# A change to a kernel

A Trainium2 kernel in raw Bass. Each change is traced through the code before it is run; then its result is given, and at the end why.

## The inputs

From the reference program:

~~~python
kernel_name = 'mk_pixart_seq_d1_seqx_r2_87c654'
~~~

The reference program's inputs, by name, type and shape:

~~~text
x: float32 [16, 224, 512]
cond_1024: float32 [16, 512]
ctx_1024: float32 [16, 750, 512]
L0_xcond_W_mod: float32 [512, 3072]
L0_xcond_b_mod: float32 [3072]
L0_xcond_W_qkv: float32 [512, 1536]
L0_xcond_b_qkv: float32 [1536]
L0_xcond_W_proj: float32 [512, 512]
L0_xcond_b_proj: float32 [512]
L0_xcond_W_qc: float32 [512, 512]
L0_xcond_b_qc: float32 [512]
L0_xcond_W_kvc: float32 [512, 1024]
L0_xcond_b_kvc: float32 [1024]
L0_xcond_W_cproj: float32 [512, 512]
L0_xcond_b_cproj: float32 [512]
L0_xcond_W_mlp1: float32 [512, 2048]
L0_xcond_b_mlp1: float32 [2048]
L0_xcond_W_mlp2: float32 [2048, 512]
L0_xcond_b_mlp2: float32 [512]
~~~

## The kernel

This version passes the check below. Parts that the changes do not touch are left out, as marked.

~~~python
from contextlib import ExitStack
import concourse.bass as bass
from concourse import mybir
ALU = mybir.AluOpType
ACT = mybir.ActivationFunctionType
F32 = mybir.dt.float32
F32R = mybir.dt.float32r
AX_X = mybir.AxisListType.X
P = 128
B, N, H = 16, 224, 512
S = 750
NH, HD = 16, 32
MLP = 4 * H
KC = H // P
HPG = P // HD
QT, QN = 2, N // 2
ST, SN = 6, S // 6
SHALF = (4 * SN, 2 * SN)
TERMS = 3
# ... lines 20 to 23 left out
class Batch:
    def __init__(self, c, i=0):
        self.c, self.i = c, i
        self.par = c % 2
    def plus(self, d):
        return Batch(self.c + d, self.i)
    def index(self):
        return self.i * 2 + self.c
    def n(self, per, k):
        return self.i * (2 * per) + (self.c * per + k)
    def pair(self, per, k=0):
        return self.i * per + ((self.c // 2) * per + k)
def wait(eng, sem, value):
    if not (isinstance(value, int) and value <= 0):
        eng.wait_ge(sem, value)
def product(pe, out, lhs, rhs, first, last):
    pe.matmul(out, lhs[0], rhs[1], start=first, stop=False)
    pe.matmul(out, lhs[1], rhs[0], start=False, stop=False)
    return pe.matmul(out, lhs[0], rhs[0], start=False, stop=last)
def alloc(nc, ctx, phase):
    def sb(name, shape, dt=F32):
        return ctx.enter_context(nc.sbuf_tensor(f"{phase}_{name}", shape, dt))
    def ps(name, shape=(P, 512)):
        return ctx.enter_context(nc.psum_tensor(f"{phase}_{name}", list(shape), F32))
    sems = []
    def sem(name):
        sems.append(nc.alloc_semaphore(f"{phase}_{name}"))
        return sems[-1]
# ... lines 52 to 58 left out
        sb, ps, sem = alloc(nc, ctx, "constants")
# ... lines 60 to 70 left out
def condition_phase(nc, cond_t, w_mod, b_mod, gates, mod_t, ident, parts, columns):
    NM = 6 * H
    with ExitStack() as ctx:
        sb, ps, sem = alloc(nc, ctx, "condition")
        c_in = sb("c_in", [P, KC, B])
# ... lines 76 to 92 left out
        high_done, low_done, columns_in = sem("high_done"), sem("low_done"), sem("columns_in")
# ... lines 94 to 141 left out
        def _(pe):
# ... lines 143 to 149 left out
            for n, m in enumerate((SHIFT_A, SCALE_A, SHIFT_M, SCALE_M)):
                for k in range(KC):
                    at = (n * KC + k) * B
# ... lines 153 to 161 left out
def load_phase(nc, phase, parts, columns):
    with ExitStack() as ctx:
        sb, ps, sem = alloc(nc, ctx, f"{phase}_load")
        stage = [sb(f"stage{s}", [P, MLP]) for s in range(RING)]
        w_in = [sem(f"w_in{s}") for s in range(RING)]
        high_done, low_done, columns_in = sem("high_done"), sem("low_done"), sem("columns_in")
        views = split_views(parts, stage)
        block = ctx.enter_context(nc.Block())
        @block.sync
        def _(sp):
            for t, (src, st, _, _, _) in enumerate(views):
                wait(sp, low_done, t - RING + 1)
                sp.dma_start(st, src).then_inc(w_in[t % RING], 16)
            for dst, src in columns:
                sp.dma_start(dst, src).then_inc(columns_in, 16)
            sp.wait_ge(columns_in, 16 * len(columns))
        @block.scalar
        def _(act):
            for t, (_, st, hi, _, f) in enumerate(views):
                act.wait_ge(w_in[t % RING], 16 * (t // RING + 1))
                act.activation(hi, st, ACT.Identity, scale=f).then_inc(high_done, 1)
        @block.vector
        def _(dve):
            for t, (_, st, hi, lo, f) in enumerate(views):
# ... lines 186 to 195 stand in the diff
        bqc = sb("bqc", [P, KC])
        bproj = sb("bproj", [QN, H])
        x_in = sb("x_in", [QN, QT, H])
        condition_phase(nc, cond_t, w_mod, b_mod, gates, mod_t, ident,
                        [(w_qkv[:, 0:H], wqkv[0][:, :, 0:H], wqkv[1][:, :, 0:H], SCALE),
# ... lines 201 to 204 left out
        mod_t = mod_t[:, 0:2 * KC]
        ROWS = TERMS * HD + 2
# ... lines 207 to 210 left out
        xT = [sb(f"xT_{s}", [P, KC, N], F32R) for s in "hl"]
        yT = [sb(f"yT_{s}", [P, KC, N], F32R) for s in "hl"]
        oT = [sb(f"oT_{s}", [P, KC, N], F32R) for s in "hl"]
        nat = [sb(f"nat_{s}", [P, KC, N], F32R) for s in "hl"]
        natq = [sb(f"natq_{s}", [P, KC, N], F32R) for s in "hl"]
        kst = sb("kst", [ROWS, 2, HPG, KC, N], F32R)
        qst = sb("qst", [ROWS, 2, HPG, KC, N], F32R)
        vt = sb("vt", [QN, 2, QT, H])
# ... lines 219 to 228 left out
        turn = sb("turn", [1, 1])
        mv1, mv2 = sb("mv1", [QN, QT, 2]), sb("mv2", [QN, QT, 2])
# ... lines 231 to 236 stand in the diff
        tx_ps = ps("tx_ps")
        or_ps = ps("or_ps")
# ... lines 239 to 243 left out
        k_ps, k_h, k_l = sem("k_ps"), sem("k_h"), sem("k_l")
        q_ps, q_h, q_l = sem("q_ps"), sem("q_h"), sem("q_l")
        c_ps, c_h, c_l = sem("c_ps"), sem("c_h"), sem("c_l")
        v_ps, v_done = sem("v_ps"), sem("v_done")
# ... lines 248 to 250 left out
        turned, exped, p_summed, constant = (sem(s) for s in ("turned", "exped", "p_summed", "constant"))
        pv_done, sum_ps, inverted, o_done = (sem(s) for s in ("pv_done", "sum_ps", "inverted", "o_done"))
        oT_h, oT_l = sem("oT_h"), sem("oT_l")
        proj_ps, proj_done, gated, summed, x1_out = (sem(s) for s in ("proj_ps", "proj_done", "gated", "summed", "x1_out"))
# ... lines 255 to 260 stand in the diff
        FILL = [[("c", 1, 1), ("k", 0, 0)], [("k", 0, 1)], [("k", 1, 0)], [("k", 1, 1), ("ty", 0, 0)],
                [("q", 0, 0), ("ty", 1, 0)], [("q", 0, 1), ("q", 1, 0)], [("q", 1, 1)], [("v", 0, 0)],
# ... lines 263 to 271 left out
        def bank_free(b, kind, c):
            mine = [f for f in BANKS if f[1] == c]
            at = [f[0] for f in mine].index(kind)
# ... lines 275 to 301 left out
        def _(sp):
# ... lines 303 to 305 left out
            def stack(b, low_done, src, dst, sems, terms):
                sp.wait_ge(low_done, b.n(2, 2))
                wait(sp, turned, b.n(NH, -NH))
                for j in range(HPG):
                    for r in range(TERMS):
                        sp.dma_start(dst[HD * r:HD * r + HD, b.par, j].bitcast(F32),
                                     src[terms[r]][HD * j:HD * j + HD].bitcast(F32)).then_inc(sems[b.par], 16)
            def place_maxima(b, g):
                sp.wait_ge(m_row, b.n(KC, g + 1))
                sp.dma_start(qst[TERMS * HD:ROWS, b.par, :, g].bitcast(F32), mrow[:].bitcast(F32)).then_inc(m_in, 16)
            def load_res(b):
# ... lines 317 to 319 left out
                sp.dma_start(gate[:], gates[0, b.c:b.c + 1].broadcast_to([QN, H])).then_inc(gate_loaded, 16)
            def store_x1(b):
                for t in range(QT):
                    sp.wait_ge(summed, b.n(2, t + 1))
                    sp.dma_start(x1[b.c, t * QN:(t + 1) * QN], y[:, t]).then_inc(x1_out, 16)
            def store_qc(b):
# ... lines 326 to 331 stand in the diff
                    load_x(b.plus(2))
                if b.c > 2:
# ... lines 334 to 339 stand in the diff
                    place_maxima(b, 1)
                if prv:
# ... lines 342 to 354 left out
            sp.wait_ge(x1_out, 32 * B)
            sp.wait_ge(qc_out, 32 * B)
        @block.tensor
        def _(pe):
            def trans(src, c, ready, b, done):
                pe.wait_ge(ready, b.n(2, 2))
                for k in range(2):
                    for t in range(QT):
                        at = k * N + t * QN
                        last = pe.transpose(tx_ps[:, at:at + QN], src[:, t, (2 * c + k) * P:(2 * c + k + 1) * P], ident[0:QN, 0:QN])
                last.then_inc(done, 1)
            def channels(c, m, w, first_chunk, src, done, halves=None):
                at = (first_chunk + m) * P
# ... lines 368 to 500 left out
        def _(dve):
            def stats(b, src, ready, value, st, mv, s_stats, s_mv):
                for t in range(QT):
                    wait(dve, ready, value(t))
                    last = dve.bn_stats(st[:, t], src[:, t])
                last.then_inc(s_stats, 1)
                dve.wait_ge(s_stats, b.n(1, 1))
                dve.memset(turn[:], 0.0)
                for t in range(QT):
                    last = dve.bn_aggr(mv[:, t], st[:, t])
                last.then_inc(s_mv, 1)
            def neg_mean(b, mv, rs, nm, s_rstd, s_nmr):
                dve.wait_ge(s_rstd, b.n(1, 1))
                dve.scalar_tensor_tensor(out=nm[:], in0=mv[:, :, 0], scalar=-1.0, in1=rs[:], op0=ALU.mult, op1=ALU.mult).then_inc(s_nmr, 1)
# ... lines 515 to 523 left out
            def lows(b, c, high, low, bias, first_chunk, dst):
                dve.wait_ge(high, b.n(2, c + 1))
# ... lines 526 to 529 left out
                last.then_inc(low, 1)
            def add_bias(b, t):
                dve.wait_ge(proj_ps, b.n(2, t + 1))
                wait(dve, x1_out, b.n(32, 0))
                dve.tensor_tensor(y[:, t], pj_ps[t][0:QN, :], bproj[:], ALU.add).then_inc(proj_done, 1)
            def low_o(b, g):
                dve.wait_ge(oT_h, b.n(KC, g + 1))
                dve.scalar_tensor_tensor(out=oT[1][:, g], in0=ou[:], scalar=bqkv[:, 2 * KC + g:2 * KC + g + 1],
                                         in1=oT[0][:, g].bitcast(F32), op0=ALU.add, op1=ALU.subtract).then_inc(oT_l, 1)
            def low_y(b, c):
# ... lines 540 to 545 stand in the diff
                dve.tensor_reduce(nmax[:, g % 2, :, j], sc_ps[h % 2][0:QN, 0:QT * N].rearrange("p (t k) -> p t k", t=QT), AX_X, ALU.max,
                                  negate=True).then_inc(maxed, 1)
            def split_maxima(b, g):
# ... lines 549 to 552 left out
                dve.tensor_tensor(nsplit[:, g % 2, :, 1], nmax[:, g % 2], nsplit[:, g % 2, :, 0].bitcast(F32), ALU.subtract).then_inc(m_l, 1)
# ... lines 554 to 573 left out
            def body(b, att, nxt, prv, old):
                z, y2, far_b = b.plus(-1), b.plus(-2), b.plus(2)
                for h in range(NH):
# ... lines 577 to 596 left out
                    if far(b) and h == 6:
                        stats(far_b, x_in, x_loaded, lambda t: far_b.n(16, 0), st1, mv1, stats1, mvs1)
                    if far(b) and h == 8:
                        neg_mean(far_b, mv1, rs1, nm1, rstd1, nmr1)
                    if prv and h == 15:
# ... lines 602 to 607 stand in the diff
            a = Batch(0)
            stats(a, x_in, x_loaded, lambda t: 0, st1, mv1, stats1, mvs1)
            neg_mean(a, mv1, rs1, nm1, rstd1, nmr1)
# ... lines 611 to 613 left out
            for h in range(NH):
# ... lines 615 to 620 left out
                if h == 8:
                    neg_mean(a.plus(1), mv1, rs1, nm1, rstd1, nmr1)
            row_max(a, 0)
            bodies(body)
        @block.scalar
        def _(act):
# ... lines 627 to 632 stand in the diff
                act.copy(xT[0][:, 2 * c:2 * c + 2], xv[:, 2 * c:2 * c + 2]).then_inc(xT_h, 1)
            def highs(b, c, ready, high, bias, first_chunk, dst):
                act.wait_ge(ready, b.n(2, c + 1))
                for m in range(2):
                    last = act.activation(dst[0][:, 2 * c + m], pj_ps[c][:, m * N:(m + 1) * N], ACT.Identity,
                                          bias=bias[:, first_chunk + m:first_chunk + m + 1])
                last.then_inc(high, 1)
            def copy_v(b, t):
                act.wait_ge(v_ps, b.n(2, t + 1))
                wait(act, pv_done, b.n(KC, -KC))
                act.copy(vt[:, b.par, t], pj_ps[t][0:QN, :]).then_inc(v_done, 1)
# ... lines 644 to 676 left out
            def body(b, att, nxt, prv, old):
                z, y2 = b.plus(-1), b.plus(-2)
                for h in range(NH):
# ... lines 680 to 691 left out
                    if far(b) and h in (9, 10):
# ... lines 693 to 698 stand in the diff
                apply_ln(a, t, x_in, x_in, rs1, nm1, nmr1, xhat1)
            for c in range(2):
                high_x(a, c)
            start = Batch(-1)
# ... lines 703 to 711 left out
        def _(pool):
            def rstd(b, mv, ve, rs, s_mv, s_ve, s_rstd):
# ... lines 714 to 717 left out
            def low_x(b, c):
                at = slice(2 * c, 2 * c + 2)
                pool.wait_ge(xT_h, b.n(2, c + 1))
                pool.tensor_tensor(xT[1][:, at], xv[:, at], xT[0][:, at].bitcast(F32), ALU.subtract).then_inc(xT_l, 1)
                pool.wait_ge(xT_l, b.n(2, c + 1))
            def sum_p(b, h):
# ... lines 724 to 727 left out
                pool.tensor_tensor(psum[:, j], prT[:, j, 0], prT[:, j, 1], ALU.add).then_inc(p_summed, 1)
            def residual(b, t):
# ... lines 730 to 733 left out
                wait(pool, summed, b.n(2, t))
# ... lines 735 to 740 stand in the diff
                a, z, y2, far_b = b.plus(1), b.plus(-1), b.plus(-2), b.plus(2)
                for h in range(NH):
                    if h == 0 and old:
                        after_sums(b, -1)
                        rstd(y2, mv2, ve2, rs2, mvs2, vareps2, rstd2)
                        pool.wait_ge(rstd2, y2.n(1, 1))
                    for o, l in late(b, h, att, prv):
                        sum_p(o, l)
# ... lines 749 to 754 stand in the diff
                        pool.wait_ge(rstd1, far_b.n(1, 1))
                    if h in (12, 13) and prv:
                        after_sums(b, h)
# ... lines 758 to 763 left out
            pool.memset(ones[:], 1.0).then_inc(constant, 1)
            pool.wait_ge(constant, 1)
            pool.memset(kst[TERMS * HD:ROWS].bitcast(F32), 1.0).then_inc(constant, 1)
            pool.wait_ge(constant, 2)
            rstd(a.plus(1), mv1, ve1, rs1, mvs1, vareps1, rstd1)
            pool.wait_ge(rstd1, 2)
# ... lines 770 to 784 stand in the diff
        cT = [sb(f"cT_{s}", [P, KC, S], F32R) for s in "hl"]
        vt = sb("vt", [SN, 2, ST, H])
        prT = sb("prT", [SN, HPG + 1, ST, N])
# ... lines 788 to 796 left out
        turn = sb("turn", [1, 1])
        mv = sb("mv", [SN, ST, 2])
        ve, rs, nm = sb("ve", [SN, ST]), sb("rs", [SN, ST]), sb("nm", [SN, ST])
        sc_ps = [ps(f"sc_ps{i}", (P, 1024)) for i in range(QT)]
        tr_ps = [ps(f"tr_ps{i}") for i in range(2)]
        pj_ps = ps("pj_ps")
        or_ps = ps("or_ps")
# ... lines 804 to 809 stand in the diff
        k_ps, k_h, k_l = sem("k_ps"), sem("k_h"), sem("k_l")
        v_ps, v_done = sem("v_ps"), sem("v_done")
# ... lines 812 to 815 left out
        st_ps, exped, pre_summed, p_summed, constant = (sem(s) for s in ("st_ps", "exped", "pre_summed", "p_summed", "constant"))
# ... lines 817 to 821 left out
        FILL = [[("k", 0, 0)], [("k", 0, 1)], [("k", 1, 0)], [("k", 1, 1)],
                [], [("k", 2, 0)], [("k", 2, 1)], [("v", 0)],
# ... lines 824 to 829 stand in the diff
            for c in range(B + 1):
                body(Batch(c), c < B, c < B - 1, c > 0)
        def far(b):
            return not (isinstance(b.i, int) and b.c > B - 3)
        def exists(b, kind):
            at = 2 if not isinstance(b.i, int) else b.c
            return {"k": at < B - 1, "v": at < B - 1, "c": at < B - 2}[kind]
        OF = {"k": 1, "v": 1, "c": 2}
        def fill_at(b, h, kinds):
            return [(f, b) for f in FILL[h] if f[0] in kinds and exists(b, f[0])]
        def bank_free(b, fill):
            before = [(b.plus(-1), f) for f in ORDER if exists(b.plus(-1) if isinstance(b.i, int) else b, f[0])]
            before += [(b, f) for f in ORDER[:ORDER.index(fill)] if exists(b, f[0])]
            o, (kind, *where) = before[-1]
            o = o.plus(OF[kind])
# ... lines 845 to 850 stand in the diff
        def tile_at(h):
            return [f[1] for f in FILL[h % NH] if f[0] == "c"]
        def bank(h, c):
            return tr_ps[(3 * h + c + sum(len(tile_at(i)) for i in range(h))) % 2]
# ... lines 855 to 868 left out
        def _(sp):
# ... lines 870 to 875 left out
            def load_q(b, g):
                wait(sp, st_ps, b.n(3 * NH, 3 * HPG * (g + 1) - 3 * NH))
                for r, s in enumerate((0, 0, 1)):
                    src = qc[bass.ds(b.index(), 1), s, g * P:(g + 1) * P].rearrange("a (j d) t -> d (a j) t", d=HD)
                    sp.dma_start(qst[HD * r:HD * r + HD, g].bitcast(F32), src).then_inc(q_stacked[g], 16)
            def stack_k(b, g):
                sp.wait_ge(k_l, b.n(2 * KC, 2 * g + 2))
                wait(sp, st_ps, b.n(3 * NH, 3 * HPG * (g + 1) - 3 * NH))
                for j in range(HPG):
                    for r, s in enumerate((0, 1, 0)):
                        sp.dma_start(kst[HD * r:HD * r + HD, g, j].bitcast(F32),
                                     nat[s][HD * j:HD * j + HD, g].bitcast(F32)).then_inc(k_stacked[g], 16)
            def place_maxima(b, g):
                sp.wait_ge(m_row, b.n(QT * KC, QT * (g + 1)))
                sp.dma_start(qst[TERMS * HD:ROWS, g].bitcast(F32), mrow[:].bitcast(F32)).then_inc(m_in, 16)
            def body(b, att, nxt, prv):
                a = b.plus(1)
                for g in (2, 3, 0, 1):
# ... lines 894 to 901 left out
                    for t in {0: (0, 1, 2), 1: (5,), 2: (), 3: ()}[g] if more(b) else ():
# ... lines 903 to 946 stand in the diff
                if t == 0:
                    pe.wait_ge(m_l, b.n(KC, g + 1))
                pe.wait_ge(maxed, b.n(NH * QT, (HPG * g + HPG - 1) * QT + t + 1))
                pe.transpose(sc_ps[t][0:2 * HPG, M0:M0 + QN], nsplit[:, g % 2, t].rearrange("p s j -> p (s j)").bitcast(F32),
                             ident[0:QN, 0:QN]).then_inc(m_ps, 1)
            def score(b, h, t):
                g, j = h // HPG, h % HPG
                if j == 0 and t == 0:
# ... lines 955 to 960 stand in the diff
                    last = pe.matmul(sc_ps[t][0:QN, SC0 + c0:SC0 + c0 + cn], qst[0:TERMS * HD, g, j, t * QN:(t + 1) * QN],
                                     kst[0:TERMS * HD, g, j, c0:c0 + cn], start=True, stop=True)
# ... lines 963 to 968 stand in the diff
                before = tile_at(step - 1)
                wait(pe, exped, b.n(3 * NH, 3 * h + (1 if c == 2 else 0 if before or c == 1 else -1)))
                prev = body_b.plus(-1) if step == 0 else body_b
                if before and c == 1 and (not isinstance(prev.i, int) or exists(prev, "c")):
                    pe.wait_ge(cT_l, prev.plus(OF["c"]).n(ST, before[0] + 1))
# ... lines 974 to 978 left out
            def pv(b, g):
                pe.wait_ge(exped, b.n(3 * NH, 3 * HPG * (g + 1)))
                if g == 0:
                    pe.wait_ge(v_done, b.n(ST, ST))
# ... lines 983 to 995 left out
            def body(b, att, nxt, prv):
                a = b.plus(1)
                for h in range(NH):
# ... lines 999 to 1011 left out
                    for o, g in late_group(b, h - 1, att, prv):
# ... lines 1013 to 1024 stand in the diff
        @block.vector
        def _(dve):
            def stats(b, t):
                wait(dve, c_loaded[t], b.n(16, 0))
# ... lines 1029 to 1063 stand in the diff
                dve.tensor_reduce(nmax[:, g % 2, t, j:j + 1], sc_ps[t][0:QN, SC0:SC0 + S], AX_X, ALU.max, negate=True).then_inc(maxed, 1)
            def split_maxima(b, g):
# ... lines 1066 to 1069 left out
                dve.tensor_tensor(nsplit[:, g % 2, :, 1], nmax[:, g % 2], nsplit[:, g % 2, :, 0].bitcast(F32),
                                  ALU.subtract).then_inc(m_l, 1)
            def copy_maxima(b, g, t):
# ... lines 1073 to 1075 left out
                dve.tensor_copy(mrow[:, t * QN:(t + 1) * QN], sc_ps[t][0:2 * HPG, M0:M0 + QN]).then_inc(m_row, 1)
# ... lines 1077 to 1084 left out
            def body(b, att, nxt, prv):
                a = b.plus(1)
                for h in range(NH):
# ... lines 1088 to 1102 left out
                    if far(b) and 2 <= h < 2 + ST:
                        stats(b.plus(2), h - 2)
                    if far(b) and h in (5, 8):
# ... lines 1106 to 1127 stand in the diff
        @block.scalar
# ... lines 1129 to 1152 stand in the diff
                    g, j = h // HPG, h % HPG
                    wait(act, p_summed, b.n(NH, h - (HPG if j else 2 * HPG) + 1))
                    wait(act, pv_done, b.n(KC, g if j else g - 1))
                act.activation(prT[:, slot(h), 2 * c:2 * c + 2], bank((h + LAG) % NH, c)[0:SN, 0:2 * N].rearrange("p (k t) -> p k t", k=2),
                               ACT.Exp).then_inc(exped, 1)
            def body(b, att, nxt, prv):
                for h in range(NH):
# ... lines 1160 to 1164 left out
                    for f, o in fill_at(b, h, "c"):
                        high(o, f)
# ... lines 1167 to 1188 stand in the diff
                pool.dma_start(o_dram[g * P:(g + 1) * P, bass.ds(b.index(), 1)].rearrange("p a t -> p (a t)"), ou[:, g % 2]).then_inc(o_out[g % 2], 16)
            def sum_p(b, h):
# ... lines 1191 to 1194 left out
                pool.tensor_tensor(part[:], prT[:, j, 0:2], prT[:, j, 2:4], ALU.add).then_inc(pre_summed, 1)
                pool.wait_ge(pre_summed, b.n(2 * NH, 2 * h + 1))
                pool.tensor_tensor(part[:], part[:], prT[:, j, 4:6], ALU.add).then_inc(pre_summed, 1)
                pool.wait_ge(pre_summed, b.n(2 * NH, 2 * h + 2))
                pool.tensor_tensor(psum[:, j], part[:, 0], part[:, 1], ALU.add).then_inc(p_summed, 1)
            def body(b, att, nxt, prv):
                for h in range(NH):
                    for o, g in late_group(b, h - 3, att, prv):
                        store(o, g)
                    if far(b) and h in (6, 9):
# ... lines 1205 to 1213 stand in the diff
def mlp_phase(nc, x1, o_dram, b_vc_t, w_cproj, b_cproj, w_mlp1, b_mlp1_t, w_mlp2, b_mlp2, gates, out, mod_t, ident, neg_half, eps):
    MC = MLP // P
    TILES = B * N // P
# ... lines 1217 to 1222 left out
    with ExitStack() as ctx:
        sb, ps, sem = alloc(nc, ctx, "mlp")
        wcp = [sb(f"wcp_{s}", [P, KC, H], F32R) for s in "hl"]
        w1 = [sb(f"w1_{s}", [P, KC, MLP], F32R) for s in "hl"]
        w2 = [sb(f"w2_{s}", [P, MC, H], F32R) for s in "hl"]
# ... lines 1228 to 1232 left out
        oT = [sb(f"oT_{s}", [P, KC, P], F32R) for s in "hl"]
# ... lines 1234 to 1237 left out
        xT = [sb(f"xT_{s}", [P, KC, GN], F32R) for s in "hl"]
        hv = sb("hv", [P, GN])
        hT = [sb(f"hT_{s}", [P, GR, GN], F32R) for s in "hl"]
        turn = sb("turn", [1, 1])
# ... lines 1242 to 1247 left out
        columns_in = sem("columns_in")
# ... lines 1249 to 1253 left out
        stats_done, mvs, vareps, rstd, nmr, xhat = (sem(s) for s in ("stats_done", "mvs", "vareps", "rstd", "nmr", "xhat"))
# ... lines 1255 to 1510 left out
            def apply_ln(u):
                n, t = u // GT, u % GT
                act.wait_ge(nmr, u + 1)
                act.activation(x_in[:], tile(n, t), ACT.Identity, bias=nm[:], scale=rs[:]).then_inc(xhat, 1)
# ... lines 1515 to 1550 left out
        def _(pool):
# ... lines 1552 to 1554 left out
            def inverse_std(u):
                pool.wait_ge(mvs, u + 1)
                wait(pool, xhat, u)
                pool.tensor_tensor(ve[:], mv[:, 1:2], eps[:, 0:1], ALU.add).then_inc(vareps, 1)
                pool.wait_ge(vareps, u + 1)
                pool.tensor_tensor(rs[:], ve[:], neg_half[:, 0:1], ALU.pow).then_inc(rstd, 1)
# ... lines 1561 to 1581 left out
def build(nc, x, context, cond_t, w_mod, b_mod, w_qkv, b_qkv_t, w_proj, b_proj, w_qc, b_qc_t, w_kvc, b_kvc_t,
          w_cproj, b_cproj, w_mlp1, b_mlp1_t, w_mlp2, b_mlp2, out):
    x1 = nc.dram_tensor("x1", (B, N, H), F32, kind="Internal").ap()
    qc = nc.dram_tensor("qc", (B, 2, H, N), F32, kind="Internal").ap()
    o_cross = nc.dram_tensor("o_cross", (H, B, N), F32, kind="Internal").ap()
    gates = nc.dram_tensor("gates", (2, B, H), F32, kind="Internal").ap()
    with ExitStack() as ctx:
        sb, ps, sem = alloc(nc, ctx, "shared")
        ident = sb("ident", [P, P])
# ... lines 1591 to 1598 stand in the diff
    import numpy as np
    import concourse.bacc as bacc
# ... lines 1601 to 1618 left out
~~~

## The check

Each version is built for the chip and then run in the instruction-level simulator with its race detector on. The run must end, and the outputs must be finite and agree with the reference within bounds. A version can fail by a data race, a semaphore race, a deadlock, NaN or inf, wrong values, a read of memory that it has not written, or a refusal by the build. The simulator fills memory that was never written with NaN and refuses most reads of bytes that still belong to an earlier tile. The race detector takes semaphore waits and drains, with what follows from them, as order. Queue order serves between TensorE's matmuls and transposes, except in the row-tile case below; on another engine it does not order a compute instruction's write after an earlier compute instruction's read, whatever the distance. It also counts as data races, when nothing orders them, two engines on one PSUM bank and 32-partition quadrant, reads included; two matmuls from different row tiles of one tiling mode into one bank and quadrant; and two Pool instructions in which different Q7 cores both read or both write the same 16 partitions, the cores being counted from each operand's start partition. A wait on an engine's compute instruction covers its earlier compute instructions. Most reads of SBUF or PSUM bytes last written under another tensor's name are refused, padding included.

## Change 1, to the kernel above

~~~diff
--- before.py
+++ after.py
@@ -186,10 +186,10 @@
                 dve.wait_ge(high_done, t + 1)
                 dve.scalar_tensor_tensor(out=lo, in0=st, scalar=f, in1=hi.bitcast(F32), op0=ALU.mult,
                                          op1=ALU.subtract).then_inc(low_done, 1)
-def self_phase(nc, x, cond_t, w_mod, b_mod, w_qkv, b_qkv_t, w_proj, b_proj, w_qc, b_qc_t, gates, x1, qc, mod_t, ident, neg_half, eps):
+def self_phase(nc, x, cond_t, w_mod, b_mod, w_qkv, b_qkv_t, w_proj, b_proj, w_qc, b_qc_t, gates, x1, qc, mod_t,
+               context, w_kvc, wqkv, wkv, wkv_raw, c_in, ident, neg_half, eps):
     with ExitStack() as ctx:
         sb, ps, sem = alloc(nc, ctx, "self")
-        wqkv = [sb(f"wqkv_{s}", [P, KC, 3 * H], F32R) for s in "hl"]
         wproj = [sb(f"wproj_{s}", [P, KC, H], F32R) for s in "hl"]
         wqc = [sb(f"wqc_{s}", [P, KC, H], F32R) for s in "hl"]
         bqkv = sb("bqkv", [P, 3 * KC])
@@ -231,6 +231,8 @@
         ve1, ve2 = sb("ve1", [QN, QT]), sb("ve2", [QN, QT])
         rs1, rs2 = sb("rs1", [QN, QT]), sb("rs2", [QN, QT])
         nm1, nm2 = sb("nm1", [QN, QT]), sb("nm2", [QN, QT])
+        st_c, mv_c = sb("st_c", [SN, ST, 6]), sb("mv_c", [SN, ST, 2])
+        ve_c, rs_c, nm_c = sb("ve_c", [SN, ST]), sb("rs_c", [SN, ST]), sb("nm_c", [SN, ST])
         sc_ps = [ps(f"sc_ps{i}") for i in range(2)]
         st_ps = [ps(f"st_ps{i}") for i in range(2)]
         pj_ps = [ps(f"pj_ps{i}") for i in range(2)]
@@ -255,6 +257,10 @@
         yT_ps, yT_h, yT_l = sem("yT_ps"), sem("yT_h"), sem("yT_l")
         qc_out = sem("qc_out")
         bias_scaled = sem("bias_scaled")
+        wkv_in = [sem(f"wkv_in{k}") for k in range(KC)]
+        wkv_h, wkv_l = sem("wkv_h"), sem("wkv_l")
+        c_loaded = [sem(f"c_loaded{t}") for t in range(ST)]
+        stats_c, mvs_c, vareps_c, rstd_c, nmr_c, chat_c = (sem(s) for s in ("stats_c", "mvs_c", "vareps_c", "rstd_c", "nmr_c", "chat_c"))
         STACK = 16 * HPG * TERMS
         LAG = 6
         block = ctx.enter_context(nc.Block())
@@ -326,6 +332,12 @@
                 sp.wait_ge(c_l, b.n(2, 2))
                 for s in range(2):
                     sp.dma_start(qc[b.c, s].rearrange("(g p) n -> p g n", p=P), natq[s][:].bitcast(F32)).then_inc(qc_out, 16)
+            def load_cross():
+                sp.wait_ge(v_ps, 2 * B)
+                for k in range(KC):
+                    sp.dma_start(wkv_raw[:, k], w_kvc[k * P:(k + 1) * P]).then_inc(wkv_in[k], 16)
+                for t in range(ST):
+                    sp.dma_start(c_in[:, t], context[0, t * SN:(t + 1) * SN]).then_inc(c_loaded[t], 16)
             def body(b, att, nxt, prv, old):
                 a, z, y3 = b.plus(1), b.plus(-1), b.plus(-3)
                 if far(b):
@@ -334,6 +346,8 @@
                     store_qc(y3)
                 if att:
                     place_maxima(b, 0)
+                if b.c == B - 1:
+                    load_cross()
                 if nxt:
                     stack(a, k_l, nat, kst, k_stacked, (0, 1, 0))
                 if att:
@@ -540,6 +554,21 @@
                 dve.wait_ge(yT_h, b.n(2, c + 1))
                 dve.tensor_tensor(yT[1][:, 2 * c:2 * c + 2], tx_ps[:, 0:2 * N].rearrange("p (m n) -> p m n", m=2),
                                   yT[0][:, 2 * c:2 * c + 2].bitcast(F32), ALU.subtract).then_inc(yT_l, 1)
+            def low_wkv(k):
+                dve.wait_ge(wkv_h, k + 1)
+                dve.tensor_tensor(wkv[1][:, k], wkv_raw[:, k], wkv[0][:, k].bitcast(F32), ALU.subtract).then_inc(wkv_l, 1)
+            def stats_context(t):
+                dve.wait_ge(c_loaded[t], 16)
+                dve.bn_stats(st_c[:, t], c_in[:, t]).then_inc(stats_c, 1)
+            def aggregate_context():
+                dve.wait_ge(stats_c, ST)
+                dve.memset(turn[:], 0.0)
+                for t in range(ST):
+                    last = dve.bn_aggr(mv_c[:, t], st_c[:, t])
+                last.then_inc(mvs_c, 1)
+            def neg_mean_context():
+                dve.wait_ge(rstd_c, 1)
+                dve.scalar_tensor_tensor(out=nm_c[:], in0=mv_c[:, :, 0], scalar=-1.0, in1=rs_c[:], op0=ALU.mult, op1=ALU.mult).then_inc(nmr_c, 1)
             def row_max(b, h):
                 g, j = h // HPG, h % HPG
                 dve.wait_ge(scored, b.n(NH, h + 1))
@@ -602,6 +631,14 @@
                         stats(z, y, summed, lambda t: z.n(2, t + 1), st2, mv2, stats2, mvs2)
                     if old and h == 0:
                         neg_mean(y2, mv2, rs2, nm2, rstd2, nmr2)
+                    if b.c == B - 1 and 5 <= h < 5 + KC:
+                        low_wkv(h - 5)
+                    if b.c == B - 1 and 9 <= h < 9 + ST:
+                        stats_context(h - 9)
+                    if b.c == B and h == 0:
+                        aggregate_context()
+                    if b.c == B and h == 2:
+                        neg_mean_context()
             dve.tensor_scalar(bqs[:], bqkv[:, 0:KC], SCALE, None, ALU.mult)
             dve.tensor_scalar(bqcs[:], bqc[:], SCALE, None, ALU.mult).then_inc(bias_scaled, 1)
             dve.wait_ge(bias_scaled, 1)
@@ -627,6 +664,12 @@
             def apply_ln(b, t, src, dst, rs, nm, s_nmr, s_out):
                 act.wait_ge(s_nmr, b.n(1, 1))
                 act.activation(dst[:, t], src[:, t], ACT.Identity, bias=nm[:, t:t + 1], scale=rs[:, t:t + 1]).then_inc(s_out, 1)
+            def high_wkv(k):
+                act.wait_ge(wkv_in[k], 16)
+                act.copy(wkv[0][:, k], wkv_raw[:, k]).then_inc(wkv_h, 1)
+            def normalize_context(t):
+                act.wait_ge(nmr_c, 1)
+                act.activation(c_in[:, t], c_in[:, t], ACT.Identity, bias=nm_c[:, t:t + 1], scale=rs_c[:, t:t + 1]).then_inc(chat_c, 1)
             def high_x(b, c):
                 act.wait_ge(xT_v, b.n(2, c + 1))
                 wait(act, v_ps, b.n(2, 0))
@@ -693,6 +736,10 @@
                         apply_ln(b.plus(2), h - 9, x_in, x_in, rs1, nm1, nmr1, xhat1)
                     for t in range(QT) if old and h == 1 else ():
                         apply_ln(y2, t, y, x_res, rs2, nm2, nmr2, xhat2)
+                    if b.c == B - 1 and 4 <= h < 4 + KC:
+                        high_wkv(h - 4)
+                    if b.c == B and 4 <= h < 4 + ST:
+                        normalize_context(h - 4)
             act.wait_ge(bias_scaled, 1)
             a = Batch(0)
             for t in range(QT):
@@ -735,6 +782,12 @@
                 pool.tensor_tensor(y[:, t], y[:, t], gate[:], ALU.mult).then_inc(gated, 1)
                 pool.wait_ge(gated, b.n(2, t + 1))
                 pool.tensor_tensor(y[:, t], y[:, t], x_res[:, t], ALU.add).then_inc(summed, 1)
+            def inverse_std_context():
+                pool.wait_ge(mvs_c, 1)
+                pool.tensor_tensor(ve_c[:], mv_c[:, :, 1], eps[0:SN, 0:ST], ALU.add).then_inc(vareps_c, 1)
+                pool.wait_ge(vareps_c, 1)
+                pool.tensor_tensor(rs_c[:], ve_c[:], neg_half[0:SN, 0:ST], ALU.pow).then_inc(rstd_c, 1)
+                pool.wait_ge(rstd_c, 1)
             def after_sums(b, h):
                 wait(pool, p_summed, min(B * NH, b.n(NH, h + 1 - LAG)))
             def body(b, att, nxt, prv, old):
@@ -749,6 +802,9 @@
                     if h in (14, 15) and far(b):
                         after_sums(b, h)
                         low_x(far_b, h - 14)
+                    if b.c == B and h == 1:
+                        after_sums(b, h)
+                        inverse_std_context()
                     if h == 7 and far(b):
                         after_sums(b, h)
                         rstd(far_b, mv1, ve1, rs1, mvs1, vareps1, rstd1)
@@ -770,15 +826,11 @@
             for c in range(2):
                 low_x(a.plus(1), c)
             bodies(body)
-def cross_phase(nc, ctx_in_dram, w_kvc, b_kvc_t, qc, o_dram, ident, neg_half, eps):
+def cross_phase(nc, ctx_in_dram, b_kvc_t, qc, o_dram, wkv, c_in, ident, neg_half, eps):
     with ExitStack() as ctx:
         sb, ps, sem = alloc(nc, ctx, "cross")
         ROWS = TERMS * HD + 2
-        wkv = [sb(f"wkv_{s}", [P, KC, 2 * H], F32R) for s in "hl"]
         bkv = sb("bkv", [P, 2 * KC])
-        c_in = sb("c_in", [SN, ST, H])
-        load_phase(nc, "cross", [(w_kvc, wkv[0], wkv[1], 1.0)],
-                   [(bkv[:], b_kvc_t), (c_in[:], ctx_in_dram[0].rearrange("(t p) n -> p t n", p=SN))])
         kst = sb("kst", [ROWS, KC, HPG, S], F32R)
         qst = sb("qst", [ROWS, KC, HPG, N], F32R)
         nat = [sb(f"nat_{s}", [P, KC, S], F32R) for s in "hl"]
@@ -804,6 +856,7 @@
         SC0 = 512 - SHALF[0]
         R0 = 256
         M0 = 768
+        columns_in = sem("columns_in")
         c_loaded = [sem(f"c_loaded{t}") for t in range(ST)]
         stats_done, mvs, vareps, rstd, nmr, chat = (sem(s) for s in ("stats_done", "mvs", "vareps", "rstd", "nmr", "chat"))
         cT_ps, cT_h, cT_l = sem("cT_ps"), sem("cT_h"), sem("cT_l")
@@ -824,6 +877,9 @@
                 [("v", 1)], [("k", 3, 0)], [("k", 3, 1), ("c", 0)], [("v", 2), ("c", 1)],
                 [("v", 3), ("c", 2)], [("v", 4), ("c", 3)], [("c", 4)], [("v", 5), ("c", 5)]]
         ORDER = [f for step in FILL for f in step if f[0] != "c"]
+        FIRST = [("k", g, half) for g in range(KC) for half in range(2)] + [("v", t) for t in range(ST)]
+        FIRST_BANKS = (pj_ps[:, 0:512], sc_ps[0][:, 0:512], sc_ps[1][:, 0:512])
+        FIRST_TILES = {10: (0,), 11: (1, 2), 12: (3,), 13: (4, 5)}
         LAG = 6
         block = ctx.enter_context(nc.Block())
         def bodies(eng, body):
@@ -845,6 +901,15 @@
             if kind == "k":
                 return k_l, o.n(2 * KC, 2 * where[0] + where[1] + 1)
             return v_done, o.n(ST, where[0] + 1)
+        def place(b, fill):
+            return pj_ps if b.c >= 0 else FIRST_BANKS[FIRST.index(fill) % len(FIRST_BANKS)]
+        def turn_bank(b, t):
+            return tr_ps[t % 2] if b.c < -1 else tr_ps[1]
+        def first_free(i):
+            i -= len(FIRST_BANKS)
+            return (k_l, i + 1) if i < 2 * KC else (v_done, i + 1 - 2 * KC)
+        def here(b):
+            return b.plus(-1)
         STEP = {f[1]: h for h, step in enumerate(FILL) for f in step if f[0] == "c"}
         def t_scores(b):
             return not isinstance(b.i, int) or b.c >= 0
@@ -903,44 +968,49 @@
                         load_c(b.plus(3), t)
             def first(b):
                 return isinstance(b.i, int) and b.c == 0
+            sp.dma_start(bkv[:], b_kvc_t).then_inc(columns_in, 16)
+            load_q(Batch(0), 0)
             for t in range(ST):
                 load_c(Batch(1), t)
+            load_q(Batch(0), 1)
             for g in range(KC):
-                load_q(Batch(0), g)
+                stack_k(Batch(0), g)
+                if g + 2 < KC:
+                    load_q(Batch(0), g + 2)
             for t in range(ST):
                 load_c(Batch(2), t)
-            for g in range(KC):
-                stack_k(Batch(0), g)
             bodies(sp, body)
         @block.tensor
         def _(pe):
             def fill_(body_b, fill):
-                if fill[0] != "c":
+                kind, *where = fill
+                if kind != "c" and body_b.c >= 0:
                     wait(pe, *bank_free(body_b, fill))
-                kind, *where = fill
+                elif kind != "c":
+                    wait(pe, *first_free(FIRST.index(fill)))
                 b = body_b.plus(OF[kind])
                 if kind == "c":
                     t, = where
-                    pe.wait_ge(chat, b.n(ST, t + 1))
-                    wait(pe, cT_l, b.n(ST, t))
+                    wait(pe, chat, here(b).n(ST, t + 1))
+                    wait(pe, cT_l, b.n(ST, t) if body_b.c >= -1 else t - 1)
                     if t_scores(body_b):
                         pe.wait_ge(exped, body_b.n(3 * NH, 3 * (STEP[t] - LAG) + 2))
                     for k in range(KC):
-                        last = pe.transpose(tr_ps[1][:, k * SN:(k + 1) * SN], c_in[:, t, k * P:(k + 1) * P], ident[0:SN, 0:SN])
+                        last = pe.transpose(turn_bank(body_b, t)[:, k * SN:(k + 1) * SN], c_in[:, t, k * P:(k + 1) * P], ident[0:SN, 0:SN])
                     last.then_inc(cT_ps, 1)
                 if kind == "k":
                     g, half = where
                     pe.wait_ge(cT_l, b.n(ST, ST if half else 4))
                     c0, cn = KHALVES[half]
                     for k in range(KC):
-                        last = product(pe, pj_ps[:, 0:cn], tuple(w[:, k, g * P:(g + 1) * P] for w in wkv),
+                        last = product(pe, place(body_b, fill)[:, 0:cn], tuple(w[:, k, g * P:(g + 1) * P] for w in wkv),
                                        tuple(c[:, k, c0:c0 + cn] for c in cT), k == 0, k == KC - 1)
                     last.then_inc(k_ps, 1)
                 if kind == "v":
                     t, = where
                     pe.wait_ge(cT_l, b.n(ST, t + 1))
                     for k in range(KC):
-                        last = product(pe, pj_ps[0:SN, :], tuple(c[:, k, t * SN:(t + 1) * SN] for c in cT),
+                        last = product(pe, place(body_b, fill)[0:SN, 0:H], tuple(c[:, k, t * SN:(t + 1) * SN] for c in cT),
                                        tuple(w[:, k, H:2 * H] for w in wkv), k == 0, k == KC - 1)
                     last.then_inc(v_ps, 1)
             def turn_maxima(b, g, t):
@@ -955,6 +1025,8 @@
                     pe.wait_ge(k_stacked[g], b.n(STACK, STACK))
                     pe.wait_ge(q_stacked[g], b.n(QSTACK, QSTACK))
                 wait(pe, maxed, b.n(NH * QT, h * QT + t - 1))
+                if b.c == 0 and h == 0:
+                    pe.wait_ge(v_done, ST)
                 if j == 1:
                     wait(pe, m_row, b.n(QT * KC, QT * (g - 1) + t + 1))
                 for c0, cn in HALVES:
@@ -963,6 +1035,8 @@
                 last.then_inc(scored_t[t], 1)
             def score_t(body_b, b, h, c):
                 g, j = h // HPG, h % HPG
+                if b.c == 0 and h == 0 and c == 0:
+                    pe.wait_ge(constant, 2)
                 if j == 0 and c == 0:
                     pe.wait_ge(m_in, b.n(16 * KC, 16 * (g + 1)))
                 step = (h + LAG) % NH
@@ -1013,12 +1087,12 @@
                         sums(o, g)
                     for f, o in fill_at(b, h, "c"):
                         fill_(o, f)
-            pe.wait_ge(constant, 2)
             for t in range(ST):
                 fill_(Batch(-2), ("c", t))
-            for h in range(NH):
-                for f, o in fill_at(Batch(-1), h, "kvc"):
-                    fill_(o, f)
+            for i, f in enumerate(FIRST):
+                fill_(Batch(-1), f)
+                for t in FIRST_TILES.get(i, ()):
+                    fill_(Batch(-1), ("c", t))
             for t in range(QT):
                 score(Batch(0), 0, t)
             bodies(pe, body)
@@ -1029,35 +1103,35 @@
                 dve.bn_stats(st[:, t], c_in[:, t]).then_inc(stats_done, 1)
             def aggregate(b, half):
                 at = range(3 * half, 3 * half + 3)
-                dve.wait_ge(stats_done, b.n(ST, 3 * half + 3))
+                dve.wait_ge(stats_done, here(b).n(ST, 3 * half + 3))
                 dve.memset(turn[:], 0.0)
                 for t in at:
                     last = dve.bn_aggr(mv[:, t], st[:, t])
                 last.then_inc(mvs, 1)
             def neg_mean(b, half):
-                dve.wait_ge(rstd, b.n(2, half + 1))
+                dve.wait_ge(rstd, here(b).n(2, half + 1))
                 at = slice(3 * half, 3 * half + 3)
                 dve.scalar_tensor_tensor(out=nm[:, at], in0=mv[:, at, 0], scalar=-1.0, in1=rs[:, at], op0=ALU.mult, op1=ALU.mult).then_inc(nmr, 1)
             def low(b, fill):
                 kind, *where = fill
-                b = b.plus(OF[kind])
+                at_b, b = b, b.plus(OF[kind])
                 if kind == "c":
                     t, = where
                     dve.wait_ge(cT_h, b.n(ST, t + 1))
                     at = slice(t * SN, (t + 1) * SN)
-                    dve.tensor_tensor(cT[1][:, :, at], tr_ps[1][:, 0:KC * SN].rearrange("p (k n) -> p k n", k=KC),
+                    dve.tensor_tensor(cT[1][:, :, at], turn_bank(at_b, t)[:, 0:KC * SN].rearrange("p (k n) -> p k n", k=KC),
                                       cT[0][:, :, at].bitcast(F32), ALU.subtract).then_inc(cT_l, 1)
                 if kind == "k":
                     g, half = where
                     c0, cn = KHALVES[half]
                     dve.wait_ge(k_h, b.n(2 * KC, 2 * g + half + 1))
-                    dve.scalar_tensor_tensor(out=nat[1][:, g, c0:c0 + cn], in0=pj_ps[:, 0:cn], scalar=bkv[:, g:g + 1],
+                    dve.scalar_tensor_tensor(out=nat[1][:, g, c0:c0 + cn], in0=place(at_b, fill)[:, 0:cn], scalar=bkv[:, g:g + 1],
                                              in1=nat[0][:, g, c0:c0 + cn].bitcast(F32), op0=ALU.add, op1=ALU.subtract).then_inc(k_l, 1)
                 if kind == "v":
                     t, = where
                     dve.wait_ge(v_ps, b.n(ST, t + 1))
                     wait(dve, pv_done, b.n(KC, -KC))
-                    dve.tensor_copy(vt[:, b.par, t], pj_ps[0:SN, :]).then_inc(v_done, 1)
+                    dve.tensor_copy(vt[:, b.par, t], place(at_b, fill)[0:SN, 0:H]).then_inc(v_done, 1)
             def row_max(b, h, t):
                 g, j = h // HPG, h % HPG
                 dve.wait_ge(scored_t[t], b.n(NH, h + 1))
@@ -1106,22 +1180,20 @@
                         aggregate(b.plus(2), (h - 5) // 3)
                     if far(b) and h in (7, 10):
                         neg_mean(b.plus(2), (h - 7) // 3)
-            def norm(b):
-                for t in range(ST):
-                    stats(b, t)
-                for half in range(2):
-                    aggregate(b, half)
-                    neg_mean(b, half)
-            dve.memset(kst[TERMS * HD:ROWS].bitcast(F32), 1.0).then_inc(constant, 1)
             dve.memset(ones[:], 1.0).then_inc(constant, 1)
-            norm(Batch(0))
             for t in range(ST):
                 low(Batch(-2), ("c", t))
-            for h in range(NH):
-                if h == 6:
-                    norm(Batch(1))
-                for f, o in fill_at(Batch(-1), h, "kvc"):
-                    low(o, f)
+            dve.wait_ge(columns_in, 16)
+            for i, f in enumerate(FIRST):
+                low(Batch(-1), f)
+                for t in {5: (0, 1), 6: (2, 3), 7: (4, 5)}.get(i, ()):
+                    stats(Batch(1), t)
+                if i in (6, 7):
+                    aggregate(Batch(1), i - 6)
+                if i in (8, 9):
+                    neg_mean(Batch(1), i - 8)
+                for t in FIRST_TILES.get(i, ()):
+                    low(Batch(-1), ("c", t))
             for t in range(QT):
                 row_max(Batch(0), 0, t)
             bodies(dve, body)
@@ -1129,24 +1201,24 @@
         def _(act):
             def apply_ln(b, t):
                 if t % 3 == 0:
-                    act.wait_ge(nmr, b.n(2, t // 3 + 1))
+                    act.wait_ge(nmr, here(b).n(2, t // 3 + 1))
                 act.activation(c_in[:, t], c_in[:, t], ACT.Identity, bias=nm[:, t:t + 1], scale=rs[:, t:t + 1]).then_inc(chat, 1)
             def high(b, fill):
                 kind, *where = fill
-                b = b.plus(OF[kind])
+                at_b, b = b, b.plus(OF[kind])
                 if kind == "c":
                     t, = where
                     act.wait_ge(cT_ps, b.n(ST, t + 1))
                     wait(act, v_ps, b.n(ST, t + 1 - ST))
                     wait(act, k_ps, b.n(2 * KC, 0 if t >= 4 else -1))
-                    act.copy(cT[0][:, :, t * SN:(t + 1) * SN], tr_ps[1][:, 0:KC * SN].rearrange("p (k n) -> p k n", k=KC)).then_inc(cT_h, 1)
+                    act.copy(cT[0][:, :, t * SN:(t + 1) * SN], turn_bank(at_b, t)[:, 0:KC * SN].rearrange("p (k n) -> p k n", k=KC)).then_inc(cT_h, 1)
                 if kind == "k":
                     g, half = where
                     c0, cn = KHALVES[half]
                     act.wait_ge(k_ps, b.n(2 * KC, 2 * g + half + 1))
                     if half == 0:
                         wait(act, k_stacked[g], b.n(STACK, 0))
-                    act.activation(nat[0][:, g, c0:c0 + cn], pj_ps[:, 0:cn], ACT.Identity, bias=bkv[:, g:g + 1]).then_inc(k_h, 1)
+                    act.activation(nat[0][:, g, c0:c0 + cn], place(at_b, fill)[:, 0:cn], ACT.Identity, bias=bkv[:, g:g + 1]).then_inc(k_h, 1)
             def exps(b, h, c):
                 act.wait_ge(st_ps, b.n(3 * NH, 3 * h + c + 1))
                 if c == 0:
@@ -1167,22 +1239,22 @@
                     if far(b) and 8 <= h < 8 + ST:
                         apply_ln(b.plus(2), h - 8)
             for t in range(ST):
-                apply_ln(Batch(0), t)
-            for t in range(ST):
                 high(Batch(-2), ("c", t))
-            for h in range(NH):
-                for t in range(ST) if h == 7 else ():
+            act.wait_ge(columns_in, 16)
+            for i, f in enumerate(FIRST):
+                high(Batch(-1), f)
+                for t in range(3 * (i - 8), 3 * (i - 7)) if i in (8, 9) else ():
                     apply_ln(Batch(1), t)
-                for f, o in fill_at(Batch(-1), h, "kvc"):
-                    high(o, f)
+                for t in FIRST_TILES.get(i, ()):
+                    high(Batch(-1), ("c", t))
             bodies(act, body)
         @block.gpsimd
         def _(pool):
             def inverse_std(b, half):
                 at = slice(3 * half, 3 * half + 3)
-                pool.wait_ge(mvs, b.n(2, half + 1))
+                pool.wait_ge(mvs, here(b).n(2, half + 1))
                 pool.tensor_tensor(ve[:, at], mv[:, at, 1], eps[0:SN, 0:3], ALU.add).then_inc(vareps, 1)
-                pool.wait_ge(vareps, b.n(2, half + 1))
+                pool.wait_ge(vareps, here(b).n(2, half + 1))
                 pool.tensor_tensor(rs[:, at], ve[:, at], neg_half[0:SN, 0:3], ALU.pow).then_inc(rstd, 1)
             def store(b, g):
                 pool.wait_ge(o_done, b.n(KC, g + 1))
@@ -1205,9 +1277,10 @@
                         inverse_std(b.plus(2), (h - 6) // 3)
                     for o, l in late(b, h, att, prv):
                         sum_p(o, l)
-            for b in (Batch(0), Batch(1)):
-                for half in range(2):
-                    inverse_std(b, half)
+            pool.memset(kst[TERMS * HD:ROWS].bitcast(F32), 1.0).then_inc(constant, 1)
+            pool.wait_ge(constant, 2)
+            for half in range(2):
+                inverse_std(Batch(1), half)
             bodies(pool, body)
             for i in range(2):
                 pool.wait_ge(o_out[i], 32 * B)
@@ -1591,8 +1664,18 @@
         neg_half, eps = sb("neg_half", [P, 8]), sb("eps", [P, 8])
         mod_t = sb("mod_t", [P, 4 * KC, B])
         constants_phase(nc, ident, neg_half, eps)
-        self_phase(nc, x, cond_t, w_mod, b_mod, w_qkv, b_qkv_t, w_proj, b_proj, w_qc, b_qc_t, gates, x1, qc, mod_t, ident, neg_half, eps)
-        cross_phase(nc, context, w_kvc, b_kvc_t, qc, o_cross, ident, neg_half, eps)
+        with ExitStack() as attention:
+            at = nc.sbuf_base
+            attention.enter_context(nc.sbuf_tensor("attention_place", [P, 2 * KC * 3 * H], F32))
+            def view(name, shape, dtype, offset):
+                return nc.alloc_sbuf_tensor_at(name, shape, dtype, offset=at + 4 * offset)
+            wqkv = [view(f"self_wqkv_{s}", [P, KC, 3 * H], F32R, i * KC * 3 * H) for i, s in enumerate("hl")]
+            wkv = [view(f"cross_wkv_{s}", [P, KC, 2 * H], F32R, i * KC * 2 * H) for i, s in enumerate("hl")]
+            wkv_raw = view("cross_wkv_raw", [P, KC, 2 * H], F32, KC * 2 * H)
+            c_in = view("cross_c_in", [SN, ST, H], F32, 2 * KC * 2 * H)
+            self_phase(nc, x, cond_t, w_mod, b_mod, w_qkv, b_qkv_t, w_proj, b_proj, w_qc, b_qc_t, gates, x1, qc, mod_t,
+                       context, w_kvc, wqkv, wkv, wkv_raw, c_in, ident, neg_half, eps)
+            cross_phase(nc, context, b_kvc_t, qc, o_cross, wkv, c_in, ident, neg_half, eps)
         mlp_phase(nc, x1, o_cross, b_kvc_t[:, KC:2 * KC], w_cproj, b_cproj, w_mlp1, b_mlp1_t, w_mlp2, b_mlp2, gates, out,
                   mod_t[:, 2 * KC:4 * KC], ident, neg_half, eps)
 def kernel(x, cond_1024, ctx_1024, **weights):
~~~

### Trace

1. Hunks in order.
   - `self_phase` takes `wqkv, wkv, wkv_raw, c_in` as arguments and no longer allocates `wqkv`.
   - Small tensors `st_c, mv_c, ve_c, rs_c, nm_c` are added.
   - Semaphores `wkv_in[4]`, `wkv_h/l`, `c_loaded[6]` and six statistics semaphores are added.
   - SP gains `load_cross` in body B-1. DVE, ACT and Pool gain the `wkv` split and the batch 0 LayerNorm in bodies B-1 and B.
   - `cross_phase` loses `load_phase` and gains `columns_in`, `FIRST`, `FIRST_BANKS`, `place`, `turn_bank`, `first_free` and `here`.
   - The SP, PE, DVE, ACT and Pool prologues are rewritten. The memset of `kst` rows 96 to 97 moves to Pool.
   - `build` reserves one place and lays views over it.

2. Views, in 4-byte words per partition.
   - The place has 2·4·1536 = 12288 words. `wqkv` takes 0–6143 and 6144–12287.
   - `wkv[0]` takes 0–4095 and `wkv[1]` takes 4096–8191. `wkv_raw` takes 4096–8191, the same bytes as `wkv[1]`. `c_in` takes 8192–11263. All fit.
   - Does the raw/low alias lose data? Chunk k of both has the same offset. ACT reads raw in `act.copy(wkv[0][:, k], wkv_raw[:, k])`. DVE waits `wkv_h, k + 1`, reads `wkv_raw[:, k]` and writes `wkv[1][:, k]` element on element. No later line reads `wkv_raw`. Names also agree: raw is read after its DMA, and `wkv[1]` after DVE.

3. Space. Cross formerly held wkv 32 KiB and c_in 12 KiB, and now holds 48 KiB: 4096 bytes more. Self grows by 264 bytes or so. The full list has left-out lines (788 to 796), so the total cannot be formed. The printed cross tensors already exceed 208 KiB in the passing version: 48000 + 14336 + 24000 + 24000 + 24576 + 26880 + 45056 = 206848, and the shared ones, `psum`, `part` and `ou` come on top. The bound in force is therefore not visible from these lines. A small risk stays.

4. Overwriting `wqkv`. Is any projection still to read it? `load_cross` waits `v_ps, 2 * B` = 32, the last V of batch 15. FILL places k and q of a batch before its v. The Trainium skill's TensorE page says MATMULs start and complete in program order, so the V count covers the earlier q and k reads. ACT's write of `wkv[0]` follows `wkv_in[k]` ≥ 16, hence SP's wait. This closes.

5. Can body B-1 deadlock? V of batch 15 is filled in body 14, so the SP wait is met. `load_cross` also stands behind `place_maxima(b, 0)`, which waits for `m_row` of group 0.
   - ACT blocks at h = 4 for `wkv_in[0]`, and DVE at h = 5 for `wkv_h`. DVE must therefore copy group 0's maxima by step 5.
   - Heads 1 to 3 are maximised in steps 0 to 2. The transposed scores of head 0 run at step 6 (LAG = 6) and need `m_in`.
   - The exact step of `copy_maxima` is in lines left out. The printed lag points to a step no later than 5, and the new DVE call stands at the end of its step.
   - No k, q or v fills remain in body 15 (nxt is false), so a short ACT stall starves little. No cycle is visible.

6. Batch 0 statistics.
   - DVE does `stats_context` at h = 9..14 of body 15, each on its own `c_loaded[t]` ≥ 16. `aggregate_context` waits `stats_c` ≥ 6 in body 16 at h = 0.
   - Pool at h = 1 waits `mvs_c`, then `vareps_c` between its two instructions. DVE at h = 2 waits `rstd_c`. ACT at h = 4..9 waits `nmr_c`.
   - Each wait points to an earlier step or to an earlier instruction of the same engine.
   - Pool's `after_sums(b, 1)` waits 16·16 + 2 − 6 = 252 of 256 sums. Sums up to h − LAG are already issued by that step, as the other calls assume.
   - The operands `eps[0:SN, 0:ST]` use 6 of 8 columns and start at partition 0.
   - ACT normalises `c_in` in place after DVE's reads, ordered through `nmr_c`.

7. Cross, batch 0 tiles.
   - `fill_(Batch(-2), ("c", t))` gives b = Batch(0). The `chat` wait is −6 + t + 1 ≤ 0 and is skipped; the data was normalised in the earlier block.
   - Bank `tr_ps[t % 2]` needs tile t − 2 evacuated, and the wait is `cT_l` ≥ t − 1. For t = 2 that is 1, for t = 5 it is 4. DVE increments `cT_l` after waiting for ACT's `cT_h`, so both readers are covered.

8. FIRST has 8 k and 6 v over 3 banks.
   - i = 0..2: `first_free` is ≤ 0. i = 3: `k_l` ≥ 1. i = 10: `k_l` ≥ 8. i = 11: `v_done` ≥ 1. i = 13: `v_done` ≥ 3. Each names exactly the fill three earlier.
   - ACT's read of a k bank precedes `k_l` through `k_h`. V is read by DVE alone.
   - Does `score` meet a FIRST bank still being read? `pe.wait_ge(v_done, ST)` at b.c = 0, h = 0 covers `sc_ps` for both t.
   - Body 0's first fill takes `bank_free` = `v_done, 6`, which covers `pj_ps`.

9. Batch 1 tiles in the prologue.
   - i = 10 gives t = 0, and i = 13 gives t = 4, 5. ACT waits `v_ps` ≥ t + 1, and at i = 13 V5 has been issued. It waits `k_ps` ≥ 7 for t < 4 and ≥ 8 otherwise; the seventh fill is the last to read the first half, and tile 3, which reaches into the second half, is covered by `v_ps` ≥ 4, since FIRST has its v fills after all its k fills. `cT` is not overwritten early.
   - PE waits `chat` ≥ t + 1 and `cT_l` ≥ 6 + t on `tr_ps[1]`.
   - Body 0's k fills wait `cT_l` 10 and 12 in steps 0 and 1, before `score_t` uses those banks at step 6.

10. Shifted counters. Without batch 0, `stats_done`, `mvs`, `vareps`, `rstd`, `nmr` and `chat` start at batch 1. `here(b)` is applied in `aggregate`, `neg_mean`, `inverse_std` (twice), `apply_ln` and PE's `chat` wait. Values for batch 1: stats 3 and 6, mvs 1 and 2, rstd 1 and 2, nmr 1 and 2. DVE has stats 0–3 before `aggregate` half 0 at i = 6, and 4–5 before half 1 at i = 7. ACT applies at i = 8 and 9, where `neg_mean` stands. `load_c`'s waits are left out.

11. Prologue order and constants.
    - SP loads `q` group 0 and batch 1's context, then stacks k group by group on `k_l` 2g + 2. PE's FIRST does not depend on those stacks. The only later SP dependence is `load_c(Batch(2))`, after all stacks.
    - `bkv` is read by ACT and DVE, and both wait `columns_in` ≥ 16.
    - `constant` has one increment each from DVE and Pool, and both printed waits ask for 2, so neither increment alone meets one. PE's wait now stands before the first `score_t`, the first printed reader of `kst` row 96. `score` reads only rows 0–95.

12. The riskiest new access is the DMA over `wqkv`, closed by `sp.wait_ge(v_ps, 2 * B)`, with the raw/low alias closed by `dve.wait_ge(wkv_h, k + 1)`. Left over are the step of `copy_maxima` (possible deadlock) and the 4 KiB in cross. Neither is shown to fail, so the forecast is a pass.

Verdict before the run: it passes the check (chance of passing: 80 in 100).

### Result

The version passed the check. It also gave the right result on a Trainium2 chip.

## Why change 1 passed

A near version failed with a semaphore race:

~~~text
SemaphoreRace: Pool (I-31636) waits for semaphore $141 cross_constant >= 1, which can be met by Pool (I-31634) (incremented it to 1) and also by DVE (I-25561) (incremented it to 2): on hardware the wait may pass after either.
~~~

From that version to this one:

~~~diff
--- before.py
+++ after.py
@@ -1279,5 +1279,5 @@
                         sum_p(o, l)
             pool.memset(kst[TERMS * HD:ROWS].bitcast(F32), 1.0).then_inc(constant, 1)
-            pool.wait_ge(constant, 1)
+            pool.wait_ge(constant, 2)
             for half in range(2):
                 inverse_std(Batch(1), half)
~~~

The easiest place to break is the semaphore `constant`. In the kernel before the change, DVE made both increments, with `dve.memset(kst[TERMS * HD:ROWS].bitcast(F32), 1.0)` and `dve.memset(ones[:], 1.0)`, and PE waited for 2. The change moves the `kst` memset to Pool, so two engines that nothing orders add one each.

The near version had `pool.wait_ge(constant, 1)` after that memset. Its message says the wait can be met by Pool (I-31634) or by DVE (I-25561): a count of 1 does not say whose write has finished. The rule comes from the message: a wait that either of two unordered increments can meet is a race. With `pool.wait_ge(constant, 2)` both are needed, the total is 2, and no choice is left. PE's `pe.wait_ge(constant, 2)`, now at the head of `score_t`, asks for the same total. DVE's increment waits for nothing from Pool in the printed lines, so no cycle arises.

The other large risk is loading over `wqkv`. `sp.wait_ge(v_ps, 2 * B)` holds the DMAs until the last V product. `dve.wait_ge(wkv_h, k + 1)` orders DVE's write of `wkv[1][:, k]` after ACT's read of the same bytes as `wkv_raw`.

The trace in hindsight. Step 11 decided it: "both printed waits ask for 2, so neither increment alone meets one" is the point on which the near version fell. Step 12 ranked the `wqkv` overwrite higher, yet its closing lines hold too.

Step 3 is false: the listed sum does not "already exceed 208 KiB". 206848 bytes are 202 KiB, 6144 bytes below 212992; with the place at 49152 the same list gives 210944, still 2048 below, before the unlisted tensors.

Step 5 guessed the step of `copy_maxima` from left-out lines, and step 6 leaned on how the sums are scheduled. The pass settles both doubts, since the run in the simulator ended without a deadlock, and also the space of step 3, since the build accepted the kernel; the chip run also gave the right result.

To carry over. When one of several initialising writes that share a semaphore moves to another engine, recount every wait on it: a wait for less than the total can be met by either engine's increment, unless the increments it does not count are ordered after the wait or after those it counts.
